# A change to a kernel

A Trainium2 kernel in raw Bass. Each change is traced through the code before it is run; then its result is given, and at the end why.

## The inputs

From the reference program:

~~~python
kernel_name = 'mk_hybrid_d2_jaxref_r8_19b6b9'
~~~

The reference program's inputs, by name, type and shape:

~~~text
L0_attn_a_hidden_states: float32 [4, 512, 256]
L0_attn_a_in_proj_w: float32 [1024, 256]
L0_attn_a_conv_w: float32 [512, 4]
L0_attn_a_conv_b: float32 [512]
L0_attn_a_x_proj_w: float32 [48, 512]
L0_attn_a_dt_proj_w: float32 [512, 16]
L0_attn_a_dt_proj_b: float32 [512]
L0_attn_a_A_log: float32 [512, 16]
L0_attn_a_D: float32 [512]
L0_attn_a_out_proj_w: float32 [256, 512]
L0_attn_b_w_atten: float32 [768, 256]
L0_attn_b_w_proj: float32 [256, 256]
L0_ffn_gate_w: float32 [32, 256]
L0_ffn_gate_b: float32 [32]
L0_ffn_w_gate: float32 [32, 256, 128]
L0_ffn_b_gate: float32 [32, 128]
L0_ffn_w_up: float32 [32, 256, 128]
L0_ffn_b_up: float32 [32, 128]
L0_ffn_w_down: float32 [32, 128, 256]
L0_ffn_b_down: float32 [32, 256]
L1_attn_a_W_qkv: float32 [256, 3072]
L1_attn_a_W_out: float32 [2048, 256]
L1_attn_a_s: float32 [1, 8, 4]
L1_attn_b_W_lat: float32 [256, 128]
L1_attn_b_b_lat: float32 [128]
L1_attn_b_W_d: float32 [256, 2048]
L1_attn_b_b_d: float32 [2048]
L1_attn_b_W_proj: float32 [2048, 256]
L1_attn_b_b_proj: float32 [256]
L1_ffn_gate_weight: float32 [128, 256]
L1_ffn_gate_up_proj: float32 [48, 192, 256]
L1_ffn_down_proj: float32 [48, 256, 96]
L1_ffn_old_to_new: int32 [128]
~~~

## The kernel

This version passes the check below. Parts that the changes do not touch are left out, as marked.

~~~python
from contextlib import ExitStack
import numpy as np
import concourse.bass as bass
from concourse import mybir
from concourse.alu_op_type import AluOpType as ALU
F32 = mybir.dt.float32
F32R = mybir.dt.float32r
BF16 = mybir.dt.bfloat16
I32 = mybir.dt.int32
U32 = mybir.dt.uint32
ACT = mybir.ActivationFunctionType
AX = mybir.AxisListType.X
P = 128
BATCH, SEQ, D_MODEL = 4, 512, 256
TOKENS = BATCH * SEQ
TILES = TOKENS // P
# ... lines 17 to 20 left out
D_INNER, D_STATE, D_CONV, DT_RANK = 512, 16, 4, 16
BLK = D_INNER // P
HALF = TOKENS // 2
M0_E, M0_K, M0_I = 32, 4, 128
M0_TILES = TOKENS * M0_K // P + M0_E
# ... lines 26 to 29 left out
        self.sem = ctx.enter_context(nc.semaphore(name))
        self.base = base
    def at(self, n):
        return self.base + n
    def counted(self, n):
        self.base += n
FROM_ONE = ("mb_fetched", "mb_conved", "mb_acted", "sc_scanned", "sc_out", "ex_rows_out0", "ex_rows_out1", "ex_rows_out2",
# ... lines 37 to 40 left out
class Steps:
    def __init__(self, eng, counter):
        self.eng, self.counter, self.n, self.loop = eng, counter, 0, 0
    def then(self, instruction):
        self.n += 1
        instruction.then_inc(self.counter.sem, 1)
        self.eng.wait_ge(self.counter.sem, self.counter.at(self.loop + self.n))
# ... lines 48 to 59 left out
def counter(c, name):
    if name not in c.counters:
        c.counters[name] = Counter(c.ctx, c.nc, name)
    return c.counters[name]
def load_residual(c):
    nc = c.nc
    loaded, made = counter(c, "x_loaded"), counter(c, "const_made")
# ... lines 67 to 86 left out
    c.filled, c.fills = counter(c, "filled"), 0
def zero_scratch(c, sp):
    blank = c.zeros[:, :].bitcast(F32)
    for name in ("scratch_xs0", "scratch_xs1"):
        rows = c.t[name].shape[0]
        sp.dma_start(c.t[name].rearrange("(p n) d -> p n d", p=P),
                     blank.rearrange("p (n d) -> p n d", n=1).to_broadcast([P, rows // P, D_MODEL])) \
          .then_inc(c.filled.sem, 16)
        c.fills += 1
def store_residual(c):
    nc = c.nc
    stored = counter(c, "x_stored")
# ... lines 99 to 104 left out
def layer_norm(c, xnT, xn=None, loads=None):
    nc = c.nc
    own, root, stat = counter(c, "ln_own"), counter(c, "ln_root"), counter(c, "ln_stat")
    normed, turned, kept = counter(c, "ln_normed"), counter(c, "ln_turned"), counter(c, "ln_kept")
    with ExitStack() as s:
        sb = lambda name, shape: s.enter_context(nc.sbuf_tensor(name, shape, F32, allow_name_mangling=True))
# ... lines 111 to 118 left out
        with nc.Block() as block:
# ... lines 120 to 126 left out
            def _(dve):
                st = Steps(dve, own)
                with dve.Fori(0, TILES) as i:
# ... lines 130 to 135 left out
                st.then(dve.tensor_tensor(tmp[:, :], tmp[:, :], tmp[:, :], ALU.mult))
                st.then(dve.tensor_scalar(var[:, :], var[:, :], 1.0 / D_MODEL, LN_EPS, ALU.mult, ALU.add))
                st.then(dve.tensor_scalar(mean[:, :], mean[:, :], 0.5, None, ALU.mult))
                st.then(dve.scalar_tensor_tensor(out=var[:, :], in0=tmp[:, :], scalar=0.25, in1=var[:, :],
                                                 op0=ALU.mult, op1=ALU.add))
                dve.wait_ge(root.sem, root.at(1))
                st.then(dve.reciprocal(rstd[:, :], tmp[:, :]))
                for i in range(TILES):
                    if i >= 2 and xn is None:
                        dve.wait_ge(turned.sem, turned.at(i - 1))
                    dve.tensor_scalar(normal(i, i % 2), c.x[:, i * D_MODEL:(i + 1) * D_MODEL],
                                      mean[:, i:i + 1], rstd[:, i:i + 1], ALU.subtract, ALU.mult) \
                       .then_inc(normed.sem, 1)
            @block.scalar
            def _(act):
                act.wait_ge(own.sem, own.at(7))
                act.activation(tmp[:, :], var[:, :], ACT.Sqrt).then_inc(root.sem, 1)
                for i in range(TILES):
                    act.wait_ge(turned.sem, turned.at(i + 1))
                    act.activation(xnT[:, 0:KC * TOKENS].rearrange("p (k n) -> p k n", k=KC)[:, :, i * P:(i + 1) * P],
# ... lines 156 to 168 left out
    own.counted(8)
# ... lines 170 to 173 left out
def mamba(c):
    nc, t = c.nc, c.t
    with ExitStack() as s:
        sb = lambda name, shape, dt=F32: s.enter_context(nc.sbuf_tensor(name, shape, dt))
        xact = sb("mb_xact", [P, BLK * TOKENS])
        zgate = sb("mb_zgate", [P, BLK * TOKENS])
        cw, cb = sb("mb_conv_w", [P, BLK * D_CONV]), sb("mb_conv_b", [P, BLK])
        a_coef = sb("mb_a", [P, BLK * D_STATE])
# ... lines 182 to 185 left out
        loaded = counter(c, "mb_loaded")
        inner = s.enter_context(ExitStack())
        xnT = inner.enter_context(nc.sbuf_tensor("mb_xnT", [P, KC * TOKENS], F32))
# ... lines 189 to 202 left out
        proj, fetched, padded = counter(c, "mb_proj"), counter(c, "mb_fetched"), counter(c, "mb_padded")
        own, conved, acted = counter(c, "mb_own"), counter(c, "mb_conved"), counter(c, "mb_acted")
        LEAD = D_CONV - 1
        WP = LEAD + SEQ
        with ExitStack() as q:
            xp = q.enter_context(nc.sbuf_tensor("mb_xpad", [P, 2 * WP], F32))
            cv = q.enter_context(nc.sbuf_tensor("mb_cv", [P, 2 * SEQ], F32))
            with nc.Block() as block:
                @block.tensor
                def _(pe):
                    pe.wait_ge(loaded.sem, loaded.at(16 * len(LOADS)))
                    for eb in range(2 * BLK):
                        with pe.Fori(0, BATCH // 2) as j:
                            for u in range(2):
# ... lines 217 to 221 left out
                                for k in range(KC):
                                    last = pe.matmul(c.banks[u][:, :],
                                                     w_in[:, k * 2 * D_INNER + eb * P:k * 2 * D_INNER + (eb + 1) * P],
                                                     xnT[:, bass.ds(j * (2 * SEQ) + (k * TOKENS + u * SEQ), SEQ)],
# ... lines 226 to 228 left out
                def _(act):
                    for b in range(BLK):
                        with act.Fori(0, BATCH // 2) as j:
# ... lines 232 to 240 left out
                            for u in range(2):
                                n = b * BATCH + j * 2 + u
                                act.wait_ge(conved.sem, conved.at(n + 1))
                                act.activation(xact[:, bass.ds(j * (2 * SEQ) + (b * TOKENS + u * SEQ), SEQ)],
                                               cv[:, u * SEQ:(u + 1) * SEQ], ACT.Silu).then_inc(acted.sem, 1)
                    for b in range(BLK):
                        with act.Fori(0, BATCH // 2) as j:
                            for u in range(2):
                                act.wait_ge(proj.sem, proj.at((BLK + b) * BATCH + j * 2 + u + 1))
                                act.activation(zgate[:, bass.ds(j * (2 * SEQ) + (b * TOKENS + u * SEQ), SEQ)],
                                               c.banks[u][:, :], ACT.Silu).then_inc(fetched.sem, 1)
                @block.vector
                def _(dve):
# ... lines 254 to 257 left out
                    for b in range(BLK):
                        with dve.Fori(0, BATCH // 2) as j:
                            for u in range(2):
                                n = b * BATCH + j * 2 + u
                                st = Steps(dve, own)
# ... lines 263 to 270 left out
                                st.then(dve.tensor_scalar(dst, xp[:, u * WP + LEAD:(u + 1) * WP], tap(LEAD),
                                                          cb[:, b:b + 1], ALU.mult, ALU.add))
                                for k in reversed(range(LEAD)):
                                    op = dve.scalar_tensor_tensor(
                                        out=dst, in0=xp[:, u * WP + k:u * WP + k + SEQ], scalar=tap(k),
                                        in1=dst, op0=ALU.mult, op1=ALU.add)
# ... lines 277 to 283 left out
        own.counted(BLK * BATCH * (D_CONV - 1))
# ... lines 285 to 287 left out
        dt = sb("mb_dt", [P, BLK * TOKENS])
        ux = sb("mb_ux", [P, BLK * TOKENS])
        bcT = t["scratch_bc"]
        xdbl, xkept, stored = counter(c, "mb_xdbl"), counter(c, "mb_xkept"), counter(c, "mb_bc_stored")
        dtp, dtr = counter(c, "mb_dtp"), counter(c, "mb_dtr")
        soft, summed = counter(c, "mb_soft"), counter(c, "mb_summed")
        with ExitStack() as q:
            dbl = q.enter_context(nc.sbuf_tensor("mb_dbl", [48, TOKENS], F32))
            with nc.Block() as block:
                @block.tensor
                def _(pe):
                    for b in range(BATCH):
                        if b >= 2:
                            pe.wait_ge(xkept.sem, xkept.at(b - 1))
                        for k in range(BLK):
                            last = pe.matmul(c.banks[b % 2][0:48, :], w_x[:, k * 48:(k + 1) * 48],
                                             xact[:, k * TOKENS + b * SEQ:k * TOKENS + (b + 1) * SEQ],
                                             start=(k == 0), stop=(k == BLK - 1))
                        last.then_inc(xdbl.sem, 1)
                    pe.wait_ge(xkept.sem, xkept.at(BATCH))
                    for n in range(BLK * BATCH):
                        k, b = divmod(n, BATCH)
                        if n >= 2:
                            pe.wait_ge(dtr.sem, dtr.at(2 * (n - 1)))
                        pe.matmul(c.banks[2 + n % 2][:, :], w_dt[:, k * P:(k + 1) * P],
                                  dbl[0:DT_RANK, b * SEQ:(b + 1) * SEQ], start=True, stop=True) \
                          .then_inc(dtp.sem, 1)
                @block.vector
                def _(dve):
                    for n in range(BLK * BATCH):
                        k = n // BATCH
                        at = slice(n * SEQ, (n + 1) * SEQ)
                        dve.wait_ge(dtp.sem, dtp.at(n + 1))
                        dve.tensor_scalar(ux[:, at], c.banks[2 + n % 2][:, :], dtb[:, k:k + 1], 0.0,
                                          ALU.add, ALU.max).then_inc(dtr.sem, 1)
                        dve.wait_ge(dtr.sem, dtr.at(2 * n + 1))
                        dve.scalar_tensor_tensor(out=dt[:, at], in0=ux[:, at], scalar=-2.0,
                                                 in1=c.banks[2 + n % 2][:, :], op0=ALU.mult, op1=ALU.add) \
                           .then_inc(dtr.sem, 1)
                    for k in range(BLK):
                        at = slice(k * TOKENS, (k + 1) * TOKENS)
                        dve.wait_ge(soft.sem, soft.at(2 + BLK + k + 1))
                        dve.tensor_tensor(dt[:, at], dt[:, at], ux[:, at], ALU.add).then_inc(summed.sem, 1)
                        dve.wait_ge(summed.sem, summed.at(k + 1))
                        dve.tensor_tensor(ux[:, at], dt[:, at], xact[:, at], ALU.mult)
                @block.scalar
                def _(act):
                    for b in range(BATCH):
                        act.wait_ge(xdbl.sem, xdbl.at(b + 1))
                        act.activation(dbl[:, b * SEQ:(b + 1) * SEQ], c.banks[b % 2][0:48, :],
                                       ACT.Copy).then_inc(xkept.sem, 1)
                    act.activation(a_coef[:, :], a_coef[:, :], ACT.Exp).then_inc(soft.sem, 1)
                    act.wait_ge(soft.sem, soft.at(1))
                    act.activation(a_coef[:, :], a_coef[:, :], ACT.Copy, scale=-1.0).then_inc(soft.sem, 1)
                    for k in range(BLK):
                        at = slice(k * TOKENS, (k + 1) * TOKENS)
                        act.wait_ge(dtr.sem, dtr.at(2 * (k + 1) * BATCH))
                        act.activation(dt[:, at], dt[:, at], ACT.Exp, bias=dtb[:, k:k + 1]).then_inc(soft.sem, 1)
                    for k in range(BLK):
                        at = slice(k * TOKENS, (k + 1) * TOKENS)
                        act.wait_ge(soft.sem, soft.at(2 + k + 1))
                        act.activation(dt[:, at], dt[:, at], ACT.Ln, bias=1.0).then_inc(soft.sem, 1)
                @block.sync
                def _(sp):
                    sp.wait_ge(xkept.sem, xkept.at(BATCH))
                    sp.dma_start(bcT, dbl[DT_RANK:48, :]).then_inc(stored.sem, 16)
                    sp.wait_ge(stored.sem, stored.at(16))
        for q, n in ((xdbl, BATCH), (xkept, BATCH), (stored, 16), (dtp, BLK * BATCH),
                     (dtr, 2 * BLK * BATCH), (soft, 2 + 2 * BLK), (summed, BLK)):
            q.counted(n)
        mamba_scan(c, xact, zgate, dt, ux, a_coef, dskip, bcT)
        outp, added = counter(c, "mb_outp"), counter(c, "mb_added")
        with nc.Block() as block:
            @block.tensor
            def _(pe):
                for i in range(TILES):
                    if i >= 2:
                        pe.wait_ge(added.sem, added.at(i - 1))
                    for k in range(BLK):
                        last = pe.matmul(c.banks[i % 2][:, 0:D_MODEL],
                                         xact[:, k * TOKENS + i * P:k * TOKENS + (i + 1) * P],
                                         w_out[:, k * D_MODEL:(k + 1) * D_MODEL],
                                         start=(k == 0), stop=(k == BLK - 1))
                    last.then_inc(outp.sem, 1)
            @block.vector
            def _(dve):
                for i in range(TILES):
                    at = slice(i * D_MODEL, (i + 1) * D_MODEL)
                    dve.wait_ge(outp.sem, outp.at(i + 1))
                    dve.tensor_tensor(c.x[:, at], c.x[:, at], c.banks[i % 2][:, 0:D_MODEL],
                                      ALU.add).then_inc(added.sem, 1)
        outp.counted(TILES)
        added.counted(TILES)
# ... lines 381 to 390 stand in the diff
        da = sb("sc_da", [P, 2 * HALF])
        hb = sb("sc_h", [P, 4 * HALF])
        bc = sb("sc_bc", [P, 4 * HALF])
        DA = [da[:, u * HALF:(u + 1) * HALF] for u in range(2)]
# ... lines 395 to 401 stand in the diff
                @block.sync
                def _(sp):
                    def fetch(n, u):
                        for dst, row in ((B[u], n), (C[u], n + D_STATE)):
                            sp.dma_start(dst, bcT[bass.ds(row, 1), lo:lo + HALF].to_broadcast([P, HALF])) \
                              .then_inc(rows[u].sem, 16)
                    for u in range(2):
                        fetch(u, u)
                    with sp.Fori(0, D_STATE // 2 - 1) as j:
                        for u in range(2):
                            sp.wait_ge(used.sem, used.at(j * (2 * BLK) + (u + 1) * BLK))
# ... lines 413 to 447 stand in the diff
                def _(dve):
                    for u in range(2):
# ... lines 450 to 473 stand in the diff
                            cut = slice(b * TOKENS + lo + q * SEQ, b * TOKENS + lo + (q + 1) * SEQ)
                            dve.wait_ge(summed.sem, summed.at(1))
                            dve.scalar_tensor_tensor(out=xact[:, cut], in0=xact[:, cut],
                                                     scalar=dskip[:, b:b + 1], in1=c.banks[2 * b + q][:, :],
                                                     op0=ALU.mult, op1=ALU.add).then_inc(gated.sem, 1)
                    dve.wait_ge(gated.sem, gated.at(2 * BLK))
                    for b in range(BLK):
                        at = slice(b * TOKENS + lo, b * TOKENS + lo + HALF)
                        dve.tensor_tensor(xact[:, at], xact[:, at], zgate[:, at], ALU.mult)
                @block.tensor
                def _(pe):
                    for k in range(8):
                        pe.matmul(c.banks[k][:, :], c.zeros[:, 0:P], c.zeros[:, :], start=True, stop=False)
                    with pe.Fori(0, D_STATE // 2) as j:
                        for v in range(2 * BLK):
                            b = v % BLK
                            pe.wait_ge(used.sem, used.at(j * (2 * BLK) + v + 1))
                            for q in range(2):
                                last = pe.matmul(c.banks[2 * b + q][:, :], c.ident[:, :],
                                                 H[v % 4][:, q * SEQ:(q + 1) * SEQ], start=False, stop=False)
                            last.then_inc(out.sem, 1)
                    for k in range(8):
# ... lines 496 to 502 stand in the diff
    nc, t = c.nc, c.t
    if which == 0:
        E, K, I, ROWS, NT, cap = M0_E, M0_K, M0_I, P, M0_TILES, None
    else:
        E, K, I, ROWS, NT, cap = M1_E, M1_K, M1_I, M1_CAP, M1_E, M1_CAP
    xs, ys = t[f"scratch_xs{which}"], t[f"scratch_ys{which}"]
    GU = 2 * I
    TK = TILES * K
    EB = -(-E * TILES // 512)
    TPBANK = TILES // EB
    with ExitStack() as s:
        sb = lambda name, shape, dt=F32: s.enter_context(nc.sbuf_tensor(name, shape, dt, allow_name_mangling=True))
        slots = sb("mo_slots", [P, TK], I32)
        weights = sb("mo_weights", [P, TK])
        tile_expert = sb("mo_tile_expert", [1, NT], I32) if cap is None else None
        w_gu = sb("mo_w_gu", [P, E * KC * GU])
        w_dn = sb("mo_w_dn", [I, E * D_MODEL])
        if which == 0:
            b_gu, b_dn = sb("mo_b_gu", [3, E * GU], BF16), sb("mo_b_dn", [3, E * D_MODEL], BF16)
        loaded, weights_in = counter(c, "mo_loaded"), counter(c, "mo_weights_in")
        scope = s.enter_context(ExitStack())
        sc = lambda name, shape, dt=F32: scope.enter_context(nc.sbuf_tensor(name, shape, dt, allow_name_mangling=True))
        xn = sc("mo_xn", [P, TILES * D_MODEL])
        gate = sc("mo_gate", [P, KC * E])
        bias = sc("mo_gate_b", [P, E])
        if which == 0:
            braw = sc("mo_braw", [E, GU + D_MODEL])
        else:
            gold, o2n = sc("mo_gold", [M1_OLD, D_MODEL]), sc("mo_o2n", [M1_OLD, 1], I32)
        WEIGHTS = [(w_gu[:, :], t[f"w_gu{which}"]), (w_dn[:, :], t[f"w_dn{which}"])]
        if which == 0:
            LOADS = [(gate[:, :].rearrange("p (k e) -> p k e", k=KC), t["gate0T"].rearrange("(k p) e -> p k e", p=P)),
                      (bias[:, :], t["gate_b"].to_broadcast([P, E])), (braw[:, :], t["b_all"])]
        else:
            LOADS = [(gold[:, :], t["gate1"]), (o2n[:, :], t["o2n"])]
        def loads(sp):
            for dst, src in LOADS:
                sp.dma_start(dst, src).then_inc(loaded.sem, 16)
            for dst, src in WEIGHTS:
                sp.dma_start(dst, src).then_inc(weights_in.sem, 16)
            sp.wait_ge(loaded.sem, loaded.at(16 * len(LOADS)))
        logit, ldone, own, pown = (counter(c, n) for n in ("mo_logit", "mo_ldone", "mo_own", "mo_pown"))
        made, ranked, expd, counted_, moved, bsplit, bstored = (
            counter(c, n) for n in ("mo_made", "mo_ranked", "mo_expd", "mo_counted", "mo_moved", "mo_bsplit", "mo_bstored"))
        placed = counter(c, "mo_placed")
        with ExitStack() as q:
            sq = lambda name, shape, dt=F32: q.enter_context(nc.sbuf_tensor(name, shape, dt, allow_name_mangling=True))
            lg = sq("mo_lg", [P, TILES * E])
            iota_e = sq("mo_iota_e", [P, E])
            with ExitStack() as qq:
                xnT = qq.enter_context(nc.sbuf_tensor("mo_xnT", [P, KC * TOKENS], F32, allow_name_mangling=True))
                layer_norm(c, xnT, xn=xn, loads=loads)
                if which == 1:
                    remap_gate(c, gold, o2n, iota_e, gate, bias)
                with nc.Block() as block:
                    @block.tensor
                    def _(pe):
                        for i in range(TILES):
                            for k in range(KC):
                                last = pe.matmul(c.banks[i // TPBANK][:, (i % TPBANK) * E:(i % TPBANK + 1) * E],
                                                 xnT[:, k * TOKENS + i * P:k * TOKENS + (i + 1) * P],
                                                 gate[:, k * E:(k + 1) * E], start=(k == 0), stop=(k == KC - 1))
                        last.then_inc(logit.sem, 1)
                    @block.vector
                    def _(dve):
                        dve.wait_ge(logit.sem, logit.at(1))
                        for g in range(EB):
                            cut = slice(g * TPBANK * E, (g + 1) * TPBANK * E)
                            dve.tensor_tensor(lg[:, cut].rearrange("p (t e) -> p t e", e=E),
                                              c.banks[g][:, 0:TPBANK * E].rearrange("p (t e) -> p t e", e=E),
                                              bias[:, :].rearrange("p (t e) -> p t e", t=1)
                                              .to_broadcast([P, TPBANK, E]), ALU.add).then_inc(ldone.sem, 1)
            logit.counted(1)
            ldone.counted(EB)
            upper = sq("mo_upper", [P, P], BF16)
            top, topi, topf = sq("mo_top", [P, TILES * 8]), sq("mo_topi", [P, TILES * 8], U32), sq("mo_topf", [P, TK])
            hot = sq("mo_hot", [P, TK * E])
            mask = sq("mo_mask", [P, TILES * E], BF16)
            reset = sq("mo_reset", [P, E * TILES])
            incl = sq("mo_incl", [P, E * TILES])
# ... lines 583 to 595 left out
            with nc.Block() as block:
# ... lines 597 to 643 left out
                def _(dve):
                    st = Steps(dve, own)
# ... lines 646 to 652 left out
                    for i in range(TILES):
                        dve.max(top[:, i * 8:(i + 1) * 8], lg[:, i * E:(i + 1) * E]).then_inc(own.sem, 1)
                    dve.wait_ge(own.sem, own.at(TILES))
                    for i in range(TILES):
                        dve.max_index(topi[:, i * 8:(i + 1) * 8], top[:, i * 8:(i + 1) * 8],
                                      lg[:, i * E:(i + 1) * E]).then_inc(own.sem, 1)
                    dve.wait_ge(own.sem, own.at(2 * TILES))
# ... lines 660 to 684 left out
                    st.then(dve.tensor_tensor(wk, wk, ssum[:, :].rearrange("p (t o) -> p t o", o=1)
                                              .to_broadcast([P, TILES, K]), ALU.mult))
# ... lines 687 to 693 left out
                    st.then(dve.tensor_tensor_scan(incl[:, :], reset[:, :], incl[:, :], 0.0, ALU.mult, ALU.add))
# ... lines 695 to 700 left out
                    if cap is None:
# ... lines 702 to 706 left out
                        st.then(dve.tensor_tensor_scan(start[:, :], cnt[:, :], nt[:, :], 0.0, ALU.mult, ALU.add))
                        st.then(dve.tensor_tensor(start[:, :], start[:, :], nt[:, :], ALU.subtract))
                        st.then(dve.tensor_scalar(off[:, :], start[:, :], float(ROWS), None, ALU.mult))
# ... lines 710 to 715 left out
                    else:
                        st.then(dve.tensor_scalar(incl[:, :], pos[:, :], float(cap), FAR, ALU.is_ge, ALU.mult))
                        st.then(dve.tensor_tensor(pos[:, :], pos[:, :], incl[:, :], ALU.add))
                        st.then(dve.tensor_tensor(te(pos), te(pos), whole(off[:, :], TILES), ALU.add))
                    for k in range(K):
                        st.then(dve.tensor_tensor(hot4[:, :, k, :], hot4[:, :, k, :], te(pos), ALU.mult))
                    st.then(dve.tensor_reduce(slotf[:, :], hot3, AX, ALU.add))
                    st.then(dve.tensor_copy(slots[:, :], slotf[:, :]))
                    if cap is not None:
                        st.then(dve.tensor_scalar(slotf[:, :], slotf[:, :], float(NT * ROWS), None, ALU.is_lt))
                        st.then(dve.tensor_tensor(weights[:, :], weights[:, :], slotf[:, :], ALU.mult))
                    moe.own = st.n
            own.counted(moe.own)
# ... lines 729 to 749 left out
        fetched = [counter(c, f"mo_fetched{i}") for i in range(NB)]
        added = counter(c, "mo_added")
        with ExitStack() as q:
            yb = q.enter_context(nc.sbuf_tensor("mo_yb", [P, NB * D_MODEL], F32, allow_name_mangling=True))
            with nc.Block() as block:
# ... lines 755 to 768 left out
                def _(dve):
                    for n in range(TK):
# ... lines 771 to 775 left out
                        dve.scalar_tensor_tensor(out=c.x[:, at], in0=yb[:, u * D_MODEL:(u + 1) * D_MODEL],
                                                 scalar=weights[:, n:n + 1], in1=c.x[:, at],
                                                 op0=ALU.mult, op1=ALU.add).then_inc(added.sem, 1)
# ... lines 779 to 783 left out
def remap_gate(c, gold, o2n, iota_e, gate, bias):
    nc = c.nc
    E = M1_E
    made, own, mm = counter(c, "rg_made"), counter(c, "rg_own"), counter(c, "rg_mm")
    with ExitStack() as s:
        sb = lambda name, shape, dt=F32: s.enter_context(nc.sbuf_tensor(name, shape, dt, allow_name_mangling=True))
        o2f, m, mb = sb("rg_o2f", [P, 1]), sb("rg_m", [P, E]), sb("rg_mb", [P, E], BF16)
        with nc.Block() as block:
# ... lines 792 to 795 left out
            def _(dve):
                st = Steps(dve, own)
# ... lines 798 to 805 left out
                dve.tensor_scalar(bias[:, :], bias[:, :], NEG, None, ALU.mult)
            @block.tensor
            def _(pe):
                pe.wait_ge(own.sem, own.at(3))
# ... lines 810 to 813 left out
    own.counted(4)
    mm.counted(1)
def experts(c, which, E, I, ROWS, NT, xs, ys, w_gu, w_dn, biases, tile_expert, weights_in):
# ... lines 817 to 819 left out
    rows_in = [counter(c, f"ex_rows_in{u}") for u in range(NR)]
    rows_out = [counter(c, f"ex_rows_out{u}") for u in range(NR)]
    x_turned, x_kept, gate_done, clipped, act_done, gated, hidden_done, h_turned, h_kept, down_done, y_kept = (
        counter(c, "ex_" + n) for n in ("x_turned", "x_kept", "gate_up", "clipped", "act", "gated", "hidden",
                                       "h_turned", "h_kept", "down", "y_kept"))
    def steps(eng, step):
        for i in range(NR):
            step(i, i)
        with eng.Fori(0, NT // NR - 2) as j:
            for v in range(NR):
                step(j * NR + (NR + v), v)
        for i in range(NT - NR, NT + NR):
            step(i, i % NR)
    def exists(i):
        return not isinstance(i, int) or 0 <= i < NT
    with ExitStack() as s:
        sb = lambda name, shape, dt=F32: s.enter_context(nc.sbuf_tensor(name, shape, dt, allow_name_mangling=True))
# ... lines 837 to 842 left out
        with nc.Block() as block:
            @block.sync
            def _(sp):
# ... lines 846 to 850 left out
                def turn(i, u):
                    sp.wait_ge(x_turned.sem, x_turned.at(i + 1))
                    load(i + NR, u)
                for u in range(NR):
                    load(u, u)
                for u in range(NR):
                    turn(u, u)
                with sp.Fori(0, NT // NR - 2) as j:
                    for u in range(NR):
                        turn(j * NR + (u + NR), u)
# ... lines 861 to 866 left out
            def _(pe):
# ... lines 868 to 904 left out
                def step(i, phase):
# ... lines 906 to 915 left out
                steps(pe, step)
            @block.scalar
            def _(act):
# ... lines 919 to 934 left out
                def step(i, phase):
# ... lines 936 to 942 left out
                steps(act, step)
            @block.vector
            def _(dve):
# ... lines 946 to 952 left out
                def hidden(i, phase):
                    u = phase % 2
                    if which == 0:
                        dve.wait_ge(clipped.sem, clipped.at(i * 2 + 2))
                        dve.wait_ge(act_done.sem, act_done.at(i + 1))
                        dve.tensor_tensor(g[u][:, :], g[u][:, :], sg[u][:, :], ALU.mult).then_inc(gated.sem, 1)
                        dve.wait_ge(gated.sem, gated.at(i + 1))
                        dve.scalar_tensor_tensor(out=h[u][:, :], in0=up[u][:, :], scalar=1.0, in1=g[u][:, :],
                                                 op0=ALU.add, op1=ALU.mult).then_inc(hidden_done.sem, 1)
                    else:
                        dve.wait_ge(act_done.sem, act_done.at(i + 1))
                        dve.tensor_tensor(h[u][:, :], sg[u][:, :], GUB[u][0:ROWS, I:GU], ALU.mult) \
# ... lines 965 to 970 left out
                def step(i, phase):
# ... lines 972 to 977 left out
                steps(dve, step)
# ... lines 979 to 986 left out
class Heads:
    def __init__(self, name, heads, dim, kv_heads, scale, causal, rot=0, interleaved=False, window=0):
        self.name, self.H, self.D, self.KH, self.scale, self.causal = name, heads, dim, kv_heads, scale, causal
# ... lines 990 to 998 left out
def rotate(st, a, dst, src, n, tile, cos, sin, t1, t2):
# ... lines 1000 to 1007 left out
    for half in range(2):
        dve.tensor_tensor(small(t1)[:, :, half, :], v(src)[:, :, half, 0:R], c_, ALU.mult)
        op = dve.tensor_tensor(small(t2)[:, :, half, :], v(src)[:, :, 1 - half, 0:R], s_, ALU.mult)
# ... lines 1011 to 1018 left out
def attention(c, a):
# ... lines 1020 to 1022 left out
    HD = a.H * a.D
    OC = HD // P
    UN = TPB * a.HG
    with ExitStack() as s:
        sb = lambda name, shape, dt=F32: s.enter_context(nc.sbuf_tensor(f"{a.name}_{name}", shape, dt))
        sig = {n: counter(c, "at_" + n) for n in (
# ... lines 1029 to 1031 left out
        at = lambda n, v: (sig[n].sem, sig[n].at(v))
# ... lines 1033 to 1050 left out
        if a.window:
            sink = sb("sink", [P, a.H])
            negsink = sb("negsink", [P, a.H])
            LOADS.append((sink[:, :], t["sinks"].to_broadcast([P, a.H])))
# ... lines 1055 to 1057 left out
        xnT = sb("xnT", [P, KC * TOKENS + SEQ])
        layer_norm(c, xnT, loads=loads)
        MW = 2 * P if a.window else P
# ... lines 1061 to 1090 left out
        def groups(eng, steps):
            steps(0, True, False)
            with eng.Fori(0, a.G - 2) as j:
# ... lines 1094 to 1106 left out
        def kept(I, u, before=0):
            return at("kept_d" if u % 2 == 0 else "kept_a", I * (UN // 2) + ((u - before) // 2 + 1))
        with nc.Block() as block:
            @block.gpsimd
            def _(pool):
# ... lines 1112 to 1131 left out
                pool.memset(xnT[:, KC * TOKENS:], 0.0).then_inc(*inc("made"))
                if a.parts:
                    pool.wait_ge(*at("loaded", 16 * len(LOADS)))
                    with pool.Fori(0, BATCH) as b:
                        with pool.Fori(0, a.G) as g:
# ... lines 1137 to 1147 left out
            def _(pe):
# ... lines 1149 to 1153 left out
                with pe.Fori(0, BATCH) as b:
# ... lines 1155 to 1192 left out
                    def score(g, u):
                        qt, hh = divmod(u, a.HG)
# ... lines 1195 to 1197 left out
                        else:
                            key = kT[:, bass.ds(g * (SEQ * (a.HG if a.KH == a.H else 1))
                                                + (hh * SEQ if a.KH == a.H else 0), keys(qt))]
# ... lines 1201 to 1203 left out
                        lo = max(qt * P - (MW - P), 0)
                        hi = (qt + 1) * P
                        pe.matmul(bank[:, lo:hi], identb[:, :], mask[:, MW - (hi - lo):MW],
# ... lines 1207 to 1216 left out
                    def values(I, g, u, before, earliest):
                        qt, hh = divmod(u, a.HG)
# ... lines 1219 to 1222 left out
                        for kb in range(nb):
                            heads = a.HG if a.KH == a.H else 1
# ... lines 1225 to 1233 left out
                    def steps(g, first, last):
                        I = b * a.G + g
                        t0 = I * TPB
                        for u in range(UN):
# ... lines 1238 to 1246 left out
                            elif not first:
# ... lines 1248 to 1251 left out
                            elif not first:
# ... lines 1253 to 1276 left out
                    def turn_y(r):
                        qt, m = divmod(r, ROUNDS)
# ... lines 1279 to 1286 left out
                    def product(r):
                        qt, m = divmod(r, ROUNDS)
# ... lines 1289 to 1303 left out
            def _(act):
                def keep_x(b):
                    for k in range(KC):
                        last = act.activation(xb[:, k * SEQ:(k + 1) * SEQ],
                                              xnT[:, bass.ds(b * SEQ + k * TOKENS, SEQ)], ACT.Copy)
# ... lines 1309 to 1311 left out
                with act.Fori(0, BATCH) as b:
# ... lines 1313 to 1335 left out
                    def expo(I, u, earliest):
                        qt, hh = divmod(u, a.HG)
# ... lines 1338 to 1352 left out
                    def steps(g, first, last):
                        I = b * a.G + g
                        for u in range(UN):
# ... lines 1356 to 1363 left out
                            elif not first:
# ... lines 1365 to 1395 left out
            def _(dve):
                dve.wait_ge(*at("loaded", 16 * len(LOADS)))
                if a.window:
                    dve.tensor_scalar(negsink[:, :], sink[:, :], -1.0, None, ALU.mult).then_inc(*inc("own_o"))
                    dve.wait_ge(*at("own_o", 1))
                with dve.Fori(0, BATCH) as b:
# ... lines 1402 to 1422 left out
                    def maximum(I, g, u):
                        qt, hh = divmod(u, a.HG)
# ... lines 1425 to 1429 left out
                        if a.window:
                            dve.scalar_tensor_tensor(out=nm[:, col:col + 1], in0=mx[:, col:col + 1],
                                                     scalar=-a.scale, in1=negsink[:, bass.ds(g * a.HG + hh, 1)],
                                                     op0=ALU.mult, op1=ALU.min).then_inc(*inc("negged"))
                        else:
                            dve.tensor_scalar(nm[:, col:col + 1], mx[:, col:col + 1], -a.scale, None,
                                              ALU.mult).then_inc(*inc("negged"))
# ... lines 1437 to 1449 left out
                    def normalize(I, g, qt, before):
# ... lines 1451 to 1453 left out
                        own = 0
                        if a.window:
# ... lines 1456 to 1458 left out
                            own = 2
                            dve.wait_ge(*at("own_n", t * OWN_N + own))
                        dve.reciprocal(rinv[:, cut], rs[:, cut]).then_inc(*inc("own_n"))
                        dve.wait_ge(*at("own_n", t * OWN_N + (own + 1)))
                        dve.tensor_tensor(
# ... lines 1464 to 1467 left out
                            ALU.mult).then_inc(*inc("normed"))
                    def steps(g, first, last):
                        I = b * a.G + g
                        for u in range(UN):
# ... lines 1472 to 1477 left out
                            elif not first:
# ... lines 1479 to 1481 left out
                            if u % a.HG == 2:
                                if u >= 3:
                                    normalize(I, g, qt - 2, 0)
                                elif not first:
# ... lines 1486 to 1526 left out
def host_layout(inputs):
# ... lines 1528 to 1533 left out
    sq, sk, sv = np.split(f("L1_attn_a_W_qkv"), (SINKS.H * SINKS.D, (SINKS.H + SINKS.KH) * SINKS.D), axis=1)
# ... lines 1535 to 1558 left out
SCRATCH = {"scratch_bc": (2 * D_STATE, TOKENS)}
# ... lines 1560 to 1576 left out
~~~

## The check

Each version is built for the chip and then run in the instruction-level simulator with its race detector on. The run must end, and the outputs must be finite and agree with the reference within bounds. A version can fail by a data race, a semaphore race, a deadlock, NaN or inf, wrong values, a read of memory that it has not written, or a refusal by the build. The simulator fills memory that was never written with NaN and refuses most reads of bytes that still belong to an earlier tile.

## Change 1, to the kernel above

~~~diff
--- before.py
+++ after.py
@@ -381,10 +381,11 @@
 def mamba_scan(c, xact, zgate, dt, ux, a_coef, dskip, bcT):
     nc = c.nc
     ST = BLK * D_STATE
+    TURNS = D_STATE // 2
     NH = 3
     rows = [counter(c, f"sc_rows{u}") for u in range(2)]
-    decay, input_, scanned = (counter(c, n) for n in ("sc_decay", "sc_input", "sc_scanned"))
-    used, out, opened, edge = (counter(c, n) for n in ("sc_used", "sc_out", "sc_opened", "sc_edge"))
+    decay, scanned = counter(c, "sc_decay"), counter(c, "sc_scanned")
+    used, out, edge = (counter(c, n) for n in ("sc_used", "sc_out", "sc_edge"))
     summed, gated, own = counter(c, "sc_summed"), counter(c, "sc_gated"), counter(c, "sc_own")
     with ExitStack() as s:
         sb = lambda name, shape, dt=F32: s.enter_context(nc.sbuf_tensor(name, shape, dt))
@@ -395,7 +396,6 @@
         H = [hb[:, u * HALF:(u + 1) * HALF] for u in range(4)]
         B = [bc[:, u * 2 * HALF:u * 2 * HALF + HALF] for u in range(2)]
         C = [bc[:, u * 2 * HALF + HALF:(u + 1) * 2 * HALF] for u in range(2)]
-        POOL_B = (0,)
         for half in range(2):
             lo = half * HALF
             with nc.Block() as block:
@@ -413,35 +413,29 @@
                             fetch(j * 2 + (u + 2), u)
                 @block.scalar
                 def _(act):
-                    with act.Fori(0, D_STATE // 2) as j:
+                    act.wait_ge(edge.sem, edge.at(2))
+                    def turn(j):
                         for v in range(2 * BLK):
                             n, b = divmod(v, BLK)
-                            step = j * (2 * BLK) + v
-                            if v >= 2:
-                                act.wait_ge(scanned.sem, scanned.at(step - 1))
-                            else:
-                                act.wait_ge(scanned.sem, scanned.at(j * (2 * BLK)))
-                            act.wait_ge(edge.sem, edge.at(2))
+                            if not (isinstance(j, int) and j == 0 and v < 2):
+                                act.wait_ge(scanned.sem, scanned.at(j * (2 * BLK) + (v - 1)))
                             act.activation(
                                 DA[v % 2].rearrange("p (b t) -> p b t", b=2)[:, :, 1:SEQ],
                                 dt[:, b * TOKENS + lo:b * TOKENS + lo + HALF]
                                 .rearrange("p (b t) -> p b t", b=2)[:, :, 1:SEQ],
                                 ACT.Exp, scale=a_coef[:, bass.ds(j * 2 + (b * D_STATE + n), 1)]) \
                                .then_inc(decay.sem, 1)
+                    turn(0)
+                    with act.Fori(0, TURNS - 1) as j:
+                        turn(j + 1)
                 @block.gpsimd
                 def _(pool):
                     with pool.Fori(0, D_STATE // 2) as j:
                         for v in range(2 * BLK):
                             n, b = divmod(v, BLK)
                             step = j * (2 * BLK) + v
-                            if b in POOL_B:
+                            if b == 0:
                                 pool.wait_ge(rows[n].sem, rows[n].at(j * 32 + 32))
-                                if v >= 4:
-                                    pool.wait_ge(out.sem, out.at(step - 3))
-                                else:
-                                    pool.wait_ge(out.sem, out.at(j * (2 * BLK)))
-                                pool.tensor_tensor(H[v % 4], ux[:, b * TOKENS + lo:b * TOKENS + lo + HALF],
-                                                   B[n], ALU.mult).then_inc(input_.sem, 1)
                             pool.wait_ge(scanned.sem, scanned.at(step + 1))
                             pool.tensor_tensor(H[v % 4], H[v % 4], C[n], ALU.mult).then_inc(used.sem, 1)
                 @block.vector
@@ -450,24 +444,30 @@
                         dve.memset(DA[u].rearrange("p (b t) -> p b t", b=2)[:, :, 0:1], 0.0) \
                            .then_inc(edge.sem, 1)
                     dve.wait_ge(edge.sem, edge.at(2))
-                    with dve.Fori(0, D_STATE // 2) as j:
+                    def input_of(j, v):
+                        n, b = divmod(v, BLK)
+                        if b == 0:
+                            dve.wait_ge(rows[n].sem, rows[n].at(j * 32 + 32))
+                        if not (isinstance(j, int) and j == 0 and v < 4):
+                            dve.wait_ge(out.sem, out.at(j * (2 * BLK) + (v - 3)))
+                        dve.tensor_tensor(H[v % 4], ux[:, b * TOKENS + lo:b * TOKENS + lo + HALF],
+                                          B[n], ALU.mult).then_inc(own.sem, 1)
+                    def turn(j):
                         for v in range(2 * BLK):
-                            n, b = divmod(v, BLK)
                             step = j * (2 * BLK) + v
-                            if b in POOL_B:
-                                dve.wait_ge(input_.sem, input_.at(j * (2 * len(POOL_B)) + n + 1))
-                            else:
-                                dve.wait_ge(rows[n].sem, rows[n].at(j * 32 + 32))
-                                if v >= 4:
-                                    dve.wait_ge(out.sem, out.at(step - 3))
-                                else:
-                                    dve.wait_ge(out.sem, out.at(j * (2 * BLK)))
-                                dve.tensor_tensor(H[v % 4], ux[:, b * TOKENS + lo:b * TOKENS + lo + HALF],
-                                                  B[n], ALU.mult).then_inc(own.sem, 1)
-                                dve.wait_ge(own.sem, own.at(j * (2 * (BLK - 1)) + n * (BLK - 1) + b))
+                            if v + 1 < 2 * BLK:
+                                input_of(j, v + 1)
+                            elif not (isinstance(j, int) and j == TURNS - 1):
+                                input_of(j + 1, 0)
+                            dve.wait_ge(own.sem, own.at(step + 1))
                             dve.wait_ge(decay.sem, decay.at(step + 1))
                             dve.tensor_tensor_scan(H[v % 4], DA[v % 2], H[v % 4], 0.0, ALU.mult, ALU.add) \
                                .then_inc(scanned.sem, 1)
+                    input_of(0, 0)
+                    turn(0)
+                    with dve.Fori(0, TURNS - 2) as j:
+                        turn(j + 1)
+                    turn(TURNS - 1)
                     for b in range(BLK):
                         at = slice(b * TOKENS + lo, b * TOKENS + lo + HALF)
                         for q in range(2):
@@ -496,7 +496,7 @@
                         last = pe.matmul(c.banks[k][:, :], c.zeros[:, 0:P], c.zeros[:, :], start=False, stop=True)
                     last.then_inc(summed.sem, 1)
             for q, n in ((rows[0], 16 * D_STATE), (rows[1], 16 * D_STATE), (decay, ST), (scanned, ST), (used, ST), (out, ST), (edge, 2),
-                         (input_, len(POOL_B) * D_STATE), (own, (BLK - len(POOL_B)) * D_STATE),
+                         (own, ST),
                          (summed, 1), (gated, 2 * BLK)):
                 q.counted(n)
 def moe(c, which):
~~~

### Trace

1. Hunks in order.
 - Setup: adds `TURNS = D_STATE // 2` = 8, and drops counters `sc_input` and `sc_opened`.
 - `POOL_B` is dropped.
 - Scalar: the edge wait moves out of the loop. Turn 0 is peeled, then `Fori(0, TURNS - 1)` runs `turn(j + 1)`. The `scanned` waits are rewritten. It writes DA[0] and DA[1].
 - Gpsimd: the b == 0 input product, its `out` wait and its `input_` increment go. The in-place product with C stays.
 - Vector: all inputs move here, issued one step ahead of the scan. Turns 0 and 7 are peeled. It touches H[0..3], B, `own`, `out`, `rows`.
 - Totals: `own` now counts ST = 64, and `input_` is gone.

2. Trip counts. Scalar runs turn 0, then j + 1 = 1..7, so 8 turns × 8 = 64 decays. Vector runs turn 0, j + 1 = 1..6, turn 7, so 64 scans. Inputs: `input_of(0, 0)`, then one per scan except the last, since `elif not (isinstance(j, int) and j == TURNS - 1)` drops it. That makes 1 + 63 = 64, equal to `(own, ST)`. Pool and PE still give 64 `used` and 64 `out`. All bases advance exactly as the semaphores do for the second half.

3. Does each scan wait for its own input? Step s waits `own.at(s + 1)`, with inputs 0..s+1 already issued. Input s is the (s+1)-th increment. All increments come from the Vector engine, whose queue the Trainium skill calls strict FIFO, and each is attached to the producing instruction. Step 0: own 1 is input 0. Step 11 (turn 1, v=3): own 12 is input 11. Step 63: own 64 is input 63. The same-engine read after write therefore has the semaphore wait the skill demands, and no other engine's increment can fill that count.

4. Reuse of H. Input t writes H[t % 4], last read by PE at step t − 4, whose `out` count is t − 3. The line is `dve.wait_ge(out.sem, out.at(j * (2 * BLK) + (v - 3)))`.
 - t=4: out 1, which is step 0, slot 0.
 - t=8 (`input_of(1, 0)`): 8 − 3 = 5, step 4, slot 0.
 - t=9: out 6, step 5, slot 1.
 - t=63: out 60, step 59, slot 3.
 
 PE increments on the second of the two matmuls reading the slot, and the skill says matmuls finish in program order. The pool product precedes PE through `used`. No stale reader or writer remains.

5. The unguarded first four inputs, in the second half. Formerly `out.at(0)` stood there. The last reads of H in half 0 are PE's, followed by eight closing matmuls and `last.then_inc(summed.sem, 1)`. Vector waits `summed.at(1)` before its gating instructions, thus before any input of half 1. In half 0 nothing in this function used H before. Closed by the `summed` wait.

6. Reuse of DA. Step s writes DA[s % 2], last read by scan s − 2, count s − 1. The code waits `scanned.at(j * 8 + (v - 1))`: s=2 gives 1, s=8 gives 7, s=9 gives 8, s=63 gives 62. All exact. Steps 0 and 1 are unguarded. In half 1, `act.wait_ge(edge.sem, edge.at(2))` stands before them, and the edge memsets are issued by Vector after all scans of half 0 and the `gated` wait, so the old reads are finished. The hoisted edge wait still precedes every activation. Column 0 is written only by the memsets, columns 1 onward only by Exp. Vector also waits edge 2 before scanning.

7. Can the look-ahead deadlock? Before scan s, Vector waits `out.at(s - 2)` inside input s + 1. That is step s − 3, already scanned in program order; Pool needs only `scanned` and rows, PE only `used`. At s=3: out 1 needs scan 0, issued. At s=7: out 5 needs scan 4, issued. The decay for s needs scan s − 2 only, also issued.
 Rows: `input_of(0, 4)` in v=3 needs `rows[1].at(32)`, fetched up front. `input_of(1, 0)` in v=7 needs `rows[0].at(64)`, which SP fetches after used 4, reached from scans 0..3. `input_of(1, 4)` is issued at step 11 and needs rows[1] 64, fetched after used 8, from scans 0..7. For the last turn, `input_of(7, 0)` needs rows[0] 256; SP's j=6 fetches it after used 52, and scans to 54 are issued by then. No cycle.

8. Could B or C be overwritten early? The refetch of B[0] in turn j waits used 8j + 4. That follows pool step 8j + 3, then scan 8j + 3, then `own.at(8j + 4)`, the last input reading B[0]. For B[1], used 8j + 8 covers input 8j + 7 likewise. Input 8j + 8 already waits for the new B[0]. Pool still waits `rows[n]` at b == 0 before reading C[n]; its later products follow on the same engine.

9. Row counts. Two DMAs share one semaphore, but both sides wait for the sum of 32 per fetch: 32, 64, ..., 256. An intermediate value cannot satisfy them, and the next fetch on that semaphore is issued only after both Vector and Pool passed their wait. Not a semaphore race. The first fetch of half 1 follows the Block boundary; its behaviour is not printed, but Vector's reads of B[1] in the earlier form relied on the same boundary, and the change adds no reader after the last `used` of a half.

10. Pool in place. `H[v % 4]` is read after `scanned.at(step + 1)`. That implies the Vector input landed, so the removed pool input and `out` wait leave no gap. Each Q7 core handles its own partitions, and no consecutive pool instruction crosses them.

11. Operands and names. Each input is fp32 [128, 1024] from SBUF in `ux` and `B[n]`, both from partition 0, so no quadrant mismatch arises. `step` survives in Pool and Vector `turn`; Scalar no longer uses it. `bass.ds` gets a plain 0 in `turn(0)`; attention does the same through `steps(0, True, False)`. `j + 1` is an expression, so `isinstance(j, int)` is false and all its waits are emitted. The largest column in a_coef is 14 + 48 + 1 = 63, in bounds. Expressions such as `(j + 1) * 8 + (-1)` have least value 7 and are never negative. The builder's handling of a negative addend is not printed.

12. Arithmetic. Inputs are still ux times B, scanned with DA, multiplied by C, and accumulated in banks 2b + q. Only the engine for b == 0 changes. PE's b = v % BLK matches. `FROM_ONE` names `sc_scanned` and `sc_out`, which remain; its other lines are left out.

13. Weighing: no fault was found. The riskiest new access is the look-ahead input writing H[0] across the turn boundary, closed by `out.at(j * (2 * BLK) + (v - 3))`; next come the unguarded first writes of half 1, closed by `summed.at(1)` and `edge.at(2)`. The version is expected to pass, with remaining doubt on unprinted builder behaviour.

Verdict before the run: it passes the check (chance of passing: 90 in 100).

### Result

The version passed the check.

## Why change 1 passed

A near version deadlocked:

~~~text
DeadlockException: Deadlock detected!
simulate(): machine quiescent with 15 timeline(s) still parked — deadlock:
  Core 0: PE waits for PL, PL waits for DVE, DVE waits for PE.
  The program has branches, so an instruction said to be still to come may never run.
  Core 0: PE is stuck at I-1749 (Matmult, kernel.py:489): sc_used (Sem151) is 7 and must be >= 8. PL I-1513 (TensorTensor, kernel.py:439) adds 1 on each pass of its loop, and PL is stuck in that loop at I-1542; 15 more instructions would add to it.
[cut]
~~~

From that version to this one (the hunks that bear on the fault; 3 others are left out):

~~~diff
--- before.py
+++ after.py
@@ -448,13 +449,14 @@
                         if b == 0:
                             dve.wait_ge(rows[n].sem, rows[n].at(j * 32 + 32))
-                        dve.wait_ge(out.sem, out.at(j * (2 * BLK) + max(v - 3, 0)))
+                        if not (isinstance(j, int) and j == 0 and v < 4):
+                            dve.wait_ge(out.sem, out.at(j * (2 * BLK) + (v - 3)))
                         dve.tensor_tensor(H[v % 4], ux[:, b * TOKENS + lo:b * TOKENS + lo + HALF],
                                           B[n], ALU.mult).then_inc(own.sem, 1)
-                    def turn(j, last):
+                    def turn(j):
                         for v in range(2 * BLK):
                             step = j * (2 * BLK) + v
                             if v + 1 < 2 * BLK:
                                 input_of(j, v + 1)
-                            elif not last:
+                            elif not (isinstance(j, int) and j == TURNS - 1):
                                 input_of(j + 1, 0)
                             dve.wait_ge(own.sem, own.at(step + 1))
@@ -463,7 +465,8 @@
                                .then_inc(scanned.sem, 1)
                     input_of(0, 0)
-                    with dve.Fori(0, D_STATE // 2 - 1) as j:
-                        turn(j, False)
-                    turn(D_STATE // 2 - 1, True)
+                    turn(0)
+                    with dve.Fori(0, TURNS - 2) as j:
+                        turn(j + 1)
+                    turn(TURNS - 1)
                     for b in range(BLK):
                         at = slice(b * TOKENS + lo, b * TOKENS + lo + HALF)
~~~

The easiest place to break is the look-ahead across a turn: at v = 7 Vector issues `input_of(j + 1, 0)` before its own scan of that step. Input t overwrites `H[t % 4]`, so it needs PE finished with step t − 4, a count of t − 3. The line `dve.wait_ge(out.sem, out.at(j * (2 * BLK) + (v - 3)))` asks just that: input 8 waits for 5, which scan 4, already issued, leads to.

The near version had `max(v - 3, 0)`, so input 8 waited for 8. The eighth `out` needs `used` 8, hence scan 7, which stands behind this wait in Vector's queue. The message shows that ring: PE waits for PL, PL for DVE, DVE for PE, with `sc_used` at 7 and needing 8. It does not name Vector's semaphore, but in the printed scan code PE adds only to `out` and `summed`, and Vector waits for `summed` only after its last scan, so it is `out`. The 7 fits steps 0 to 6 if that counter starts at 0; the list `FROM_ONE` is printed only in part.

Without the clamp, the first four inputs would ask for counts below or at the start. `if not (isinstance(j, int) and j == 0 and v < 4)` skips them, and `input_of(0, 0)` and the peeled `turn(0)` supply the plain integer. In the second half `summed.at(1)` has already ordered those writes. The deciding rule comes from the code: a look-ahead wait may count only steps whose scans precede it.

The trace in hindsight. The forecast was right. Step 7 decided it, with step 4: before scan s Vector waits for `out` s − 2, so at scan 7 that wait needs only scan 4. Step 13 names the same access and line. Recounted, 64 inputs and scans, `out` 5, 6 and 60, rows 256 and `used` 52 all hold. 

Step 9 rested partly on a Block boundary whose behaviour is not printed, and step 11 on the builder's handling of a negative addend. The pass settles in the simulator that this version builds with `(v - 3)` and that neither place raises an error there; a chip run is not run.

To carry over. When an in-order engine issues the next step's input before the current scan, recompute the reuse wait where the look-ahead crosses the loop turn: it must count only steps whose scans are already issued, so a clamp such as `max(v - 3, 0)` has to be tested at v = 0.
